# A change to a kernel

A Trainium2 kernel in raw Bass for eight cores. Each change is traced through the code before it is run; then its result is given, and at the end why.

## The inputs

From the reference program:

~~~python
kernel_name = 'mk_decoder_postln_d1_seqx_r8_474e57'
~~~

The reference program's inputs, by name, type and shape, before any split over the cores:

~~~text
x: float32 [8, 128, 512]
ctx_4096: float32 [8, 128, 512]
L0_attn_Wq: float32 [512, 512]
L0_attn_Wk: float32 [512, 128]
L0_attn_Wv: float32 [512, 128]
L0_attn_Wo: float32 [512, 512]
L0_xattn_Wq: float32 [512, 4096]
L0_xattn_Wk: float32 [512, 512]
L0_xattn_Wv: float32 [512, 512]
L0_xattn_Wo: float32 [4096, 512]
L0_ffn_gate_w: float32 [8, 512]
L0_ffn_base_w: float32 [512, 512]
L0_ffn_base_b: float32 [512]
L0_ffn_lora_A: float32 [8, 16, 512]
L0_ffn_lora_B: float32 [8, 512, 16]
~~~

## The kernel

This version passes the check below. Parts that the changes do not touch are left out, as marked.

~~~python
import itertools
from contextlib import ExitStack
import numpy as np
import concourse.bass as bass
from concourse import mybir
F32 = mybir.dt.float32
F32R = mybir.dt.float32r
BF16 = mybir.dt.bfloat16
U32 = mybir.dt.uint32
ALU = mybir.AluOpType
ACT = mybir.ActivationFunctionType
AX_X = mybir.AxisListType.X
NCORES = 8
P = 128
B, T, D = 8, 128, 512
C = D // P
H, KV, HD = 32, 8, 16
GS = H // KV
HALF = HD // 2
KD = KV * HD
NS = KV
QUAD = 2 * HD
XH, XG, XD = 32, 4, 128
HB = 4
QBLOCKS = XH // HB
BLOCK_G = XH // XG // HB
NU = XH // 2
XSCALE = float(XD) ** -0.5
KEYS = 2 * T
E, R, TOPK = 8, 16, 2
ER = E * R
SCALING = 2.0
EPS = 1e-5
MASKED = -1e30
BIAS_ROWS = 3
C_COS, C_SIN, C_NSIN, C_IOTA = 0, HD, HD + HALF, HD + 2 * HALF
C_N = C_IOTA + E
XK, XV = 0, 1
def q_block(b):
    return 2 + b if b < 3 else 2 * b
def o_block(b):
    return 5 + 2 * b if b < QBLOCKS - 2 else 2 + QBLOCKS + b
BASE = 2 + 2 * QBLOCKS
LORA = BASE + 1
NW = LORA + 1
AG = ER + E
RAWS, SPLITS = 4, 6
EARLY = 4
OUT_SLOTS = 4
OUT_HALVES = [0] + [2] * 6 + [1] * 5 + [3] * 3 + [2]
def decoder(nc, x, xt_in, context, sa_wq, sa_wkv, sa_wo, stream, lora, base_b, table, out):
    with ExitStack() as ctx:
        def sbuf(name, shape, dt=F32, scope=ctx):
            return scope.enter_context(nc.sbuf_tensor(name, shape, dt))
        def sem(name):
            return ctx.enter_context(nc.semaphore(name))
        bank = [ctx.enter_context(nc.psum_tensor(f"bank{i}", [P, 512], F32)) for i in range(8)]
        ident = sbuf("ident", [P, P])
        identb = sbuf("identb", [P, P], BF16)
        maskb = sbuf("maskb", [P, P], BF16)
        consts = sbuf("consts", [P, C_N])
        ones = sbuf("ones", [1, P])
        x1 = sbuf("x1", [P, D])
        y = sbuf("y", [P, D])
        xth = sbuf("xth", [P, C, T], F32R)
        xtl = sbuf("xtl", [P, C, T], F32R)
        stats = sbuf("stats", [P, 2, 6])
        meanvar = sbuf("meanvar", [P, 3, 2])
        rms = sbuf("rms", [P, 3, 3])
        squares = sbuf("squares", [P, 3])
        shift = sbuf("shift", [P, 1])
        eps = sbuf("eps", [P, 1])
        unread = sbuf("unread", [P, 6])
        raw = [sbuf(f"raw{i}", [P, C, D]) for i in range(RAWS)]
        wh = [sbuf(f"wh{i}", [P, C, D], F32R) for i in range(EARLY)]
        wl = [sbuf(f"wl{i}", [P, C, D], F32R) for i in range(EARLY)]
        cx_raw = sbuf("cx_raw", [P, C, T])
        cxh = sbuf("cxh", [P, C, T], F32R)
        cxl = sbuf("cxl", [P, C, T], F32R)
        kraw = sbuf("kraw", [P, D])
        kh = sbuf("kh", [P, XG, KEYS], F32R)
        kl = sbuf("kl", [P, XG, KEYS], F32R)
        vh = sbuf("vh", [P, 2, XG, XD], F32R)
        vl = sbuf("vl", [P, 2, XG, XD], F32R)
        sa = ExitStack()
        wkv = sbuf("wkv", [P, C, 2 * KD], F32, sa)
        wo = sbuf("wo", [P, C, D], F32, sa)
        xt = sbuf("xt", [P, C, T], F32, sa)
        rot2 = sbuf("rot2", [P, 4, H // 2, HD], F32, sa)
        qrot = sbuf("qrot", [P, 2, D // 2], F32, sa)
        kpad = sbuf("kpad", [P, 2, 2, NS // 2, 2, HD], F32, sa)
        qt = sbuf("qt", [P, C, T], F32, sa)
# ... lines 93 to 109 left out
        xp = sbuf("xp", [P, 2, 2, KEYS], F32, xa)
        xpth = sbuf("xpth", [P, 2, 2, 2 * T], F32R, xa)
        xptl = sbuf("xptl", [P, 2, 2, 2 * T], F32R, xa)
        xoh = sbuf("xoh", [P, OUT_SLOTS, 2 * T], F32R, xa)
        xol = sbuf("xol", [P, OUT_SLOTS, 2 * T], F32R, xa)
        xmax = sbuf("xmax", [P, 2, 2], F32, xa)
        xsum = sbuf("xsum", [P, 2, 2, 2], F32, xa)
# ... lines 117 to 136 left out
        wq_in = [sem(f"wq_in{part}") for part in range(4)]
        raw_in = [sem(f"raw_in{s}") for s in range(RAWS)]
        first_keys_in, first_values_in = sem("first_keys_in"), sem("first_values_in")
        bias_in, stored = sem("bias_in"), sem("stored")
        w_hi, w_hi_pool, w_split = sem("w_hi"), sem("w_hi_pool"), sem("w_split")
        xt_landed, k_ready, v_ready, q_ready = (sem(n) for n in ("xt_landed", "k_ready", "v_ready", "q_ready"))
        roped_k, roped_q, v_copied = sem("roped_k"), sem("roped_q"), sem("v_copied")
        kt_ready, kt_copied, qt_ready, qt_copied = (sem(n) for n in ("kt_ready", "kt_copied", "qt_ready", "qt_copied"))
        s_ready, max_set, exp_done = (sem(n) for n in ("s_ready", "max_set", "exp_done"))
        pt_ready, pt_copied, pt_copied_dve = (sem(n) for n in ("pt_ready", "pt_copied", "pt_copied_dve"))
        sum_ready, at_ready = sem("sum_ready"), sem("at_ready")
        at_copied, proj_ready = sem("at_copied"), sem("proj_ready")
        cx_hi, cx_split = sem("cx_hi"), sem("cx_split")
        x1_ready, x1t_ready, x1_hi, x1_split = (sem(n) for n in ("x1_ready", "x1t_ready", "x1_hi", "x1_split"))
        k_done, k_copied, kx_ready, k_hi, k_split = (sem(n) for n in ("k_done", "k_copied", "kx_ready", "k_hi", "k_split"))
        v_done, v_hi, v_split = sem("v_done"), sem("v_hi"), sem("v_split")
        xq_done, xq_copied, xqt_ready, xq_hi, xq_split = (
            sem(n) for n in ("xq_done", "xq_copied", "xqt_ready", "xq_hi", "xq_split"))
        xs_done, xmax_set, xexp_done, xp_normed = (sem(n) for n in ("xs_done", "xmax_set", "xexp_done", "xp_normed"))
        xpt_ready, xpt_hi, xpt_split = sem("xpt_ready"), sem("xpt_hi"), sem("xpt_split")
        xo_ready, xo_hi, xo_split, xout_done = (sem(n) for n in ("xo_ready", "xo_hi", "xo_split", "xout_done"))
        x2_ready, x2t_ready = sem("x2_ready"), sem("x2t_ready")
        x2t_copied = [sem(f"x2t_copied{a}") for a in range(2)]
        base_skip, bias_set = sem("base_skip"), sem("bias_set")
        std_set, std_ready, std_copied, spread_set = (sem(n) for n in ("std_set", "std_ready", "std_copied", "spread_set"))
        ag_ready, top_set, top_exp, wlow_set = (sem(n) for n in ("ag_ready", "top_set", "top_exp", "wlow_set"))
        lw_ready, lw_copied, ff_ready, out_set = (sem(n) for n in ("lw_ready", "lw_copied", "ff_ready", "out_set"))
        var_ready, sd_ready, ff_done, left_set = (sem(n) for n in ("var_ready", "sd_ready", "ff_done", "left_set"))
        dve_chain = sem("dve_chain")
        block = ctx.enter_context(nc.Block())
        QB, KEYB, VALB, QTB, KTB = bank[0:2], bank[6], bank[0], (bank[5], bank[1]), (bank[0], bank[6])
        SC, WO_ACC = bank[2:6], bank[7]
        KB, VB, KXB, X1B = (bank[4], bank[0]), bank[1], bank[2], (bank[3], bank[5])
        XS, XPT, XO, XQT, XQ, XY = bank[0:2], bank[2:4], bank[4], bank[5], bank[6], bank[7]
        WARM_START, WARM_NORM = 6, 6
        X2B, FFB, AGB, LWB, IDLE = bank[0:2], bank[2:4], bank[4], bank[5], bank[6]
        def PT(w):
            return bank[6] if w % 2 == 0 else bank[0]
        def SUM(c):
            return (bank[1] if c < C - 1 else bank[3])[:, 0:T]
        def AT(c):
            return bank[1][:, T:2 * T] if c < 2 else bank[2][:, 0:T] if c == 2 else bank[5][:, 0:T]
        DVE_WAVES = (1, 3, 5)
        ACT_WAVES = [w for w in range(NS) if w not in DVE_WAVES]
        def PT_COPIED(w):
            if w in DVE_WAVES:
                return pt_copied_dve, DVE_WAVES.index(w) + 1
            return pt_copied, ACT_WAVES.index(w) + 1
        def chunked(ap):
            return ap[:, :].rearrange("p (c n) -> p c n", c=C)
        def flat(ap):
            return ap.rearrange("p a b -> p (a b)")
        def raw_count(n):
            return 16 * (n // RAWS + 1)
        HALVES = [slice(a * (D // 2), (a + 1) * (D // 2)) for a in range(2)]
        def piece(tile, n, j):
            return tile[n % len(tile)][:, j, :]
        def base_rows(c):
            return raw[BASE % RAWS][:, c, :]
        def lora_rows():
            return flat(raw[LORA % RAWS][:])[:, 0:D]
        def gate_rows(c):
            return flat(raw[LORA % RAWS][:])[:, D + c * AG:D + (c + 1) * AG]
        PIECES = [(n, j) for n in range(BASE) for j in range(C)]
        POOL_PIECES = [(n, j) for n in (XK, XV) for j in range(C)]
        ACT_PIECES = [piece for piece in PIECES if piece not in POOL_PIECES]
        def piece_no(n, j):
            return n * C + j + 1
        def HIGH_SET(n, j):
            if (n, j) in POOL_PIECES:
                return w_hi_pool, POOL_PIECES.index((n, j)) + 1
            return w_hi, ACT_PIECES.index((n, j)) + 1
        @block.sync
        def _(sp):
            def query_weights(a, half):
                chunks = slice(half * C // 2, (half + 1) * C // 2)
                sp.dma_start(wq[:, a, chunks, :], sa_wq[a, :, chunks, :]).then_inc(wq_in[2 * a + half], 16)
            sp.dma_start(xt[:], xt_in).then_inc(xt_landed, 16)
            query_weights(0, 0)
            sp.dma_start(consts[:], table).then_inc(consts_in, 16)
            query_weights(0, 1)
            sp.dma_start(wkv[:, :, 0:KD], sa_wkv[:, :, 0:KD]).then_inc(wk_in, 16)
            sp.wait_ge(wq_in[0], 16)
            query_weights(1, 0)
            sp.wait_ge(wq_in[1], 16)
# ... lines 222 to 225 left out
            for n in range(NW):
# ... lines 227 to 233 left out
                elif n == XV:
                    sp.dma_start(wo[:], sa_wo).then_inc(wo_in, 16)
                    sp.dma_start(raw[n][:, 0:C // 2, :], stream[n][:, 0:C // 2, :]).then_inc(first_values_in, 16)
                    sp.dma_start(raw[n][:, C // 2:, :], stream[n][:, C // 2:, :]).then_inc(raw_in[n], 16)
                else:
                    sp.dma_start(raw[n % RAWS][:], stream[n]).then_inc(raw_in[n % RAWS], 16)
                if n == BASE:
# ... lines 241 to 247 left out
        def _(pool):
# ... lines 249 to 268 left out
            for n, j in PIECES:
                if (n, j) in POOL_PIECES:
                    if j < C // 2:
                        pool.wait_ge(first_keys_in if n == XK else first_values_in, 16)
                    else:
                        pool.wait_ge(raw_in[n], 16)
                    pool.tensor_copy(piece(wh, n, j), piece(raw, n, j)).then_inc(w_hi_pool, 1)
# ... lines 276 to 295 left out
        def _(pe):
            def transpose_blocks(dst, srcs):
                for j, s in enumerate(srcs):
                    last = pe.transpose(dst[:, j * P:(j + 1) * P], s, ident[:])
                return last
            def passes(lh, ll, rh, rl):
                return [(ll, rh), (lh, rl), (lh, rh)]
            def run(o, ops, first=True, last=True):
                for i, (l, r) in enumerate(ops):
                    mm = pe.matmul(o, l, r, start=(first and i == 0), stop=(last and i == len(ops) - 1),
                                   skip_group_check=True)
                return mm
            def times_block(sh, sl, n, chunks=range(C)):
                ops = []
                for c in chunks:
                    ops += passes(sh[:, c, :], sl[:, c, :], wh[n % SPLITS][:, c, :], wl[n % SPLITS][:, c, :])
                return ops
            def warm_up(n, unread_bank=bank[4]):
                column, row = (nc.const_aps.tensor(1.0, [P, width], BF16) for width in (1, 512))
                for _ in range(n):
                    pe.matmul(unread_bank[0:1, :], column, row, start=True, stop=True)
            def project_q(a, chunks):
                if a == 0 and chunks[0] == 0:
                    pe.wait_ge(xt_landed, 16)
                for c in chunks:
                    if c % (C // 2) == 0:
                        pe.wait_ge(wq_in[2 * a + c // (C // 2)], 16)
                    mm = pe.matmul(QB[a][:, 0:D // 2], xt[:, c, :], wq[:, a, c, :],
                                   start=(c == 0), stop=(c == C - 1), skip_group_check=True)
                    if c == C - 1:
                        mm.then_inc(q_ready, 1)
            def project_k():
                pe.wait_ge(wk_in, 16)
                for c in range(C):
                    mm = pe.matmul(KEYB[:, 0:KD], xt[:, c, :], wkv[:, c, 0:KD], start=(c == 0), stop=(c == C - 1),
                                   skip_group_check=True)
                mm.then_inc(k_ready, 1)
            def project_v():
                pe.wait_ge(wv_in, 16)
                pe.wait_ge(kt_copied, 1)
                for c in range(C):
                    mm = pe.matmul(VALB[:, 0:KD], xt[:, c, :], wkv[:, c, KD:2 * KD], start=(c == 0), stop=(c == C - 1),
                                   skip_group_check=True)
                mm.then_inc(v_ready, 1)
            def add_x(chunks):
                for c in chunks:
                    pe.matmul(WO_ACC[:, c * P:(c + 1) * P], xt[:, c, :], ident[:], start=(c == 0), stop=False,
                              skip_group_check=True)
            def transpose_k(half):
                pe.wait_ge(roped_k, half + 1)
                transpose_blocks(KTB[half], [kpad[:, half, e].rearrange("p r e d -> p (r e d)") for e in range(2)])\
                    .then_inc(kt_ready, 1)
            def transpose_q(half):
                pe.wait_ge(roped_q, half + 1)
                transpose_blocks(QTB[half], [qrot[:, half, j * P:(j + 1) * P] for j in range(2)]).then_inc(qt_ready, 1)
            def masked(waves):
                for w in waves:
                    if w >= NS // 2:
                        pe.wait_ge(exp_done, w - NS // 2 + 1)
                    elif w == NS // 2 - 1:
                        pe.wait_ge(qt_copied, 1)
                    pe.matmul(SC[w % (NS // 2)][:], identb[:], maskb[:].unsqueeze(1).to_broadcast([P, GS, T]),
                              start=True, stop=False, skip_group_check=True)
            def scores(half, slots):
                pe.wait_ge(kt_copied, half + 1)
                pe.wait_ge(qt_copied, half + 1)
                for j in range(2):
                    for r in slots:
                        rows = slice(r * QUAD, (r + 1) * QUAD)
                        mm = pe.matmul(SC[r][:, 2 * j * T:2 * (j + 1) * T], qt[rows, 2 * half + j, :], kt[rows, half, :],
                                       start=False, stop=(j == 1), skip_group_check=True)
                        if j == 1:
                            mm.then_inc(s_ready, 1)
            def transpose_probs(w):
                pe.wait_ge(exp_done, w + 1)
                if w == 0:
                    pe.wait_ge(kt_copied, 2)
                elif w == 1:
                    pe.wait_ge(v_copied, 1)
                elif w >= 2:
                    pe.wait_ge(*PT_COPIED(w - 2))
                transpose_blocks(PT(w), [probs[:, w % 2, j, :] for j in range(GS)]).then_inc(pt_ready, 1)
            def by_quadrant(o, c, stationary):
                for e in range(2):
                    for quad in range(4):
                        w, i = 2 * c + quad // 2, 2 * (quad % 2) + e
                        mm = pe.matmul(o[quad * QUAD:(quad + 1) * QUAD, 0:T], stationary(w, (1 - e) * HD),
                                       pt[:, w % 4, i, :], start=(e == 0), stop=(e == 1), skip_group_check=True)
                return mm
            def weigh_values(c):
# ... lines 386 to 398 left out
            def project_out(c):
                pe.wait_ge(at_copied, c + 1)
                if c == 0:
                    pe.wait_ge(wo_in, 16)
                mm = pe.matmul(WO_ACC[:], attn_t[:, c, :], wo[:, c, :], start=False, stop=(c == C - 1),
                               skip_group_check=True)
                if c == C - 1:
                    mm.then_inc(proj_ready, 1)
            def project_keys(src, chunks=range(C)):
                for c in chunks:
                    if src == 0:
                        if c == 0:
                            pe.wait_ge(exp_done, NS - 1)
                        pe.wait_ge(cx_split, 1)
                        pe.wait_ge(w_split, piece_no(XK, c))
                    else:
                        pe.wait_ge(x1_split, 2)
                    mm = run(KB[src][:], times_block(*((cxh, cxl), (xth, xtl))[src], XK, (c,)), c == 0, c == C - 1)
                    if c == C - 1:
                        mm.then_inc(k_done, 1)
            def project_values(src, chunks=range(C)):
                for c in chunks:
                    if src == 0:
                        if c == 0:
                            pe.wait_ge(at_copied, C)
                        pe.wait_ge(w_split, piece_no(XV, c))
                    elif c == 0:
                        pe.wait_ge(v_split, 1)
                    mm = run(VB[:], times_block(*((cxh, cxl), (xth, xtl))[src], XV, (c,)), c == 0, c == C - 1)
                    if c == C - 1:
                        mm.then_inc(v_done, 1)
            def transpose_keys(src):
                pe.wait_ge(k_copied, src + 1)
                if src == 0:
                    pe.wait_ge(at_copied, C)
                else:
                    pe.wait_ge(k_split, 1)
                transpose_blocks(KXB, [kraw[:, g * XD:(g + 1) * XD] for g in range(XG)]).then_inc(kx_ready, 1)
            def transpose_x1():
                for a in range(2):
                    pe.wait_ge(x1_ready, a + 1)
                    transpose_blocks(X1B[a], [x1[:, c * P:(c + 1) * P] for c in (2 * a, 2 * a + 1)]).then_inc(x1t_ready, 1)
            def project_queries(b, halves=(0, 1)):
                n = q_block(b)
                for half in halves:
                    pe.wait_ge(w_split, piece_no(n, 2 * half + 1))
                    if half == 0:
                        if b == 0:
                            pe.wait_ge(x1_split, 2)
                            pe.wait_ge(at_copied, C)
                        else:
                            pe.wait_ge(xq_copied, b)
                    mm = run(XQ[:], times_block(xth, xtl, n, range(2 * half, 2 * half + 2)), half == 0, half == 1)
                    if half == 1:
                        mm.then_inc(xq_done, 1)
            def transpose_queries(b):
                pe.wait_ge(xq_copied, b + 1)
                if b >= 1:
                    pe.wait_ge(xq_split, b)
                transpose_blocks(XQT, [qraw[:, j * XD:(j + 1) * XD] for j in range(HB)]).then_inc(xqt_ready, 1)
            def cross_scores(u):
                b, g = u // 2, u // 2 // BLOCK_G
                if u % 2 == 0:
                    pe.wait_ge(xq_split, b + 1)
                if u == 0:
                    pe.wait_ge(k_split, 2)
                elif u == 1:
                    pe.wait_ge(v_split, 2)
                else:
                    pe.wait_ge(xp_normed, u - 1)
                for j in range(2):
                    h = 2 * (u % 2) + j
                    mm = run(XS[u % 2][:, j * KEYS:(j + 1) * KEYS],
                             passes(xqh[:, b % 2, h, :], xql[:, b % 2, h, :], kh[:, g, :], kl[:, g, :]))
                mm.then_inc(xs_done, 1)
            def cross_transpose(u):
                pe.wait_ge(xp_normed, u + 1)
                if u >= 2:
                    pe.wait_ge(xpt_split, u - 1)
                transpose_blocks(XPT[u % 2], [xp[:, u % 2, j, s * T:(s + 1) * T] for s in range(2) for j in range(2)])\
                    .then_inc(xpt_ready, 1)
            def cross_values(u):
                g = u // 2 // BLOCK_G
                pe.wait_ge(xpt_hi, u + 1)
                if u >= 1:
                    pe.wait_ge(xo_split, u)
                ops = []
                for s in range(2):
                    ops += [(vl[:, s, g, :], xpth[:, u % 2, s, :]), (vh[:, s, g, :], xpth[:, u % 2, s, :])]
                run(XO[:, 0:2 * T], ops, True, False)
                pe.wait_ge(xpt_split, u + 1)
                run(XO[:, 0:2 * T], [(vh[:, s, g, :], xptl[:, u % 2, s, :]) for s in range(2)], False, True)\
                    .then_inc(xo_ready, 1)
            def cross_out(u, heads=(0, 1)):
                n, slot = o_block(u // 2), u % OUT_SLOTS
                pe.wait_ge(xo_hi, u + 1)
                if u % 2 == 0:
                    pe.wait_ge(w_split, piece_no(n, C - 1))
                high, low = [], []
                for j in heads:
                    cols, h = slice(j * T, (j + 1) * T), 2 * (u % 2) + j
                    high += [(xoh[:, slot, cols], wl[n % SPLITS][:, h, :]), (xoh[:, slot, cols], wh[n % SPLITS][:, h, :])]
                    low += [(xol[:, slot, cols], wh[n % SPLITS][:, h, :])]
                run(XY[:], high, (u, heads[0]) == (0, 0), False)
                pe.wait_ge(xo_split, u + 1)
                mm = run(XY[:], low, False, (u, heads[-1]) == (NU - 1, 1))
                if heads[-1] == 1:
                    mm.then_inc(xout_done, 1)
            next_half = itertools.count()
            def cross_outs(count):
                while count:
                    u, j = divmod(next(next_half), 2)
                    if j == 0 and count >= 2:
                        next(next_half)
                        cross_out(u)
                        count -= 2
                    else:
                        cross_out(u, (j,))
                        count -= 1
            warm_up(WARM_START)
            pe.wait_ge(made, 5)
            masked(range(NS // 2 - 1))
            project_q(0, (0, 1))
            add_x((0, 1))
            project_q(0, (2, 3))
            add_x((2, 3))
            project_k()
            transpose_q(0)
            project_q(1, (0,))
            masked((NS // 2 - 1,))
            transpose_k(0)
            project_q(1, (1,))
            scores(0, range(NS // 2))
            transpose_k(1)
            project_q(1, (2, 3))
# ... lines 534 to 542 left out
            masked((6, 7))
            scores(1, (2, 3))
            transpose_probs(4)
            weigh_values(1)
            transpose_probs(5)
            project_out(0)
            transpose_probs(6)
            transpose_probs(7)
            weigh_values(2)
            weigh_values(3)
            project_out(1)
            project_out(2)
            project_out(3)
            project_keys(0)
            project_values(0, (0,))
            transpose_x1()
            project_values(0, (1, 2, 3))
            project_keys(1)
            transpose_keys(0)
            project_queries(0)
            transpose_keys(1)
            project_values(1, (0,))
            transpose_queries(0)
            project_values(1, (1, 2, 3))
            cross_scores(0)
            project_queries(1)
            cross_scores(1)
            for u in range(NU):
                b = u // 2 + 2
                if u == 0:
                    cross_transpose(0)
                if u % 2 == 0 and b - 1 < QBLOCKS:
                    transpose_queries(b - 1)
                if 1 <= u < NU - 1:
                    cross_scores(u + 1)
                if u == NU - 1:
                    cross_outs(2)
                if u >= 1:
                    cross_transpose(u)
                if b < QBLOCKS:
                    project_queries(b, (u % 2,))
                cross_outs(OUT_HALVES[u])
                cross_values(u)
                if u == NU - 1:
                    pe.matmul(XY[:], ident[:], x1[:], start=False, stop=False, skip_group_check=True)
            cross_outs(2)
            pe.wait_ge(xpt_split, NU)
            pe.wait_ge(raw_in[LORA % RAWS], raw_count(LORA))
            pe.wait_ge(base_skip, C)
            warm_up(WARM_NORM, IDLE)
            for a in range(2):
                pe.wait_ge(x2_ready, a + 1)
                transpose_blocks(X2B[a], [x1[:, c * P:(c + 1) * P] for c in (2 * a, 2 * a + 1)]).then_inc(x2t_ready, 1)
            for c in range(C):
                if c % 2 == 0:
                    pe.wait_ge(x2t_copied[c // 2], 1)
                mm = pe.matmul(AGB[:, 0:AG], x2t[:, c, :], gate_rows(c), start=(c == 0), stop=(c == C - 1))
            mm.then_inc(ag_ready, 1)
            for c in range(C):
                if c == C - 1:
                    pe.wait_ge(wlow_set, 1)
                    pe.transpose(LWB[:, 0:T], wlow[:], ident[:]).then_inc(lw_ready, 1)
                for a in range(2):
                    pe.matmul(FFB[a][:, 0:D // 2], x2t[:, c, :], base_rows(c)[:, HALVES[a]], start=(c == 0), stop=False,
                              skip_group_check=True)
            pe.wait_ge(std_set, 1)
            pe.transpose(IDLE[0:BIAS_ROWS, 0:T], std_cols[:].bitcast(F32), ident[:]).then_inc(std_ready, 1)
            pe.wait_ge(lw_copied, 1)
            for a in range(2):
                pe.matmul(FFB[a][:, 0:D // 2], lw[:], lora_rows()[:, HALVES[a]], start=False, stop=False,
                          skip_group_check=True)
            pe.wait_ge(std_copied, 1)
            pe.wait_ge(bias_set, 6)
            for a in range(2):
                pe.matmul(FFB[a][:, 0:D // 2], std_rows[:], bias_rows[:, HALVES[a]], start=False, stop=True,
                          skip_group_check=True).then_inc(ff_ready, 1)
        @block.scalar
        def _(act):
            pieces = iter(ACT_PIECES)
            def copy(o, i, scale=1.0):
                return act.activation(o, i, ACT.Copy, scale=scale)
            def weights_high(count):
                for _ in range(count):
                    n, j = next(pieces, (None, None))
                    if n is None:
                        return
                    if j == 0:
                        act.wait_ge(raw_in[n % RAWS], raw_count(n))
                        if n == EARLY:
                            act.wait_ge(proj_ready, 1)
                        if n >= SPLITS:
                            act.wait_ge(*LAST_USE(n - SPLITS))
                    copy(piece(wh, n, j), piece(raw, n, j)).then_inc(w_hi, 1)
            def LAST_USE(n):
                if n == XK:
                    return k_done, 2
                if n == XV:
                    return v_done, 2
                for b in range(QBLOCKS):
                    if n == q_block(b):
                        return xq_done, b + 1
                    if n == o_block(b):
                        return xout_done, 2 * b + 2
            def exponentials(g):
                act.wait_ge(max_set, g + 1)
                if g >= 2:
                    act.wait_ge(pt_ready, g - 1)
                for i in range(GS):
                    last = act.activation(probs[:, g % 2, i, :], SC[g % len(SC)][:, i * T:(i + 1) * T], ACT.Exp,
                                          bias=smax[:, g % len(SC), i:i + 1])
                last.then_inc(exp_done, 1)
            def keys_in_blocks():
                for half in range(2):
                    act.wait_ge(kt_ready, half + 1)
                    copy(kt[:, half, :], KTB[half][:, 0:2 * T]).then_inc(kt_copied, 1)
            def queries_scaled(half):
                act.wait_ge(qt_ready, half + 1)
                copy(qt[:, 2 * half:2 * half + 2, :], QTB[half][:, 0:2 * T].rearrange("p (c n) -> p c n", c=2), HD ** -0.5)\
                    .then_inc(qt_copied, 1)
            def probs_copy(g):
                act.wait_ge(pt_ready, g + 1)
                if g >= 4:
                    act.wait_ge(at_ready, g // 2 - 1)
                copy(pt[:, g % 4], chunked(PT(g))).then_inc(pt_copied, 1)
            def keys_copy(src):
                act.wait_ge(k_done, src + 1)
                if src == 1:
                    act.wait_ge(kx_ready, 1)
                copy(kraw[:], KB[src][:]).then_inc(k_copied, 1)
            def keys_high(src):
                act.wait_ge(kx_ready, src + 1)
                copy(kh[:, :, src * T:(src + 1) * T], chunked(KXB)).then_inc(k_hi, 1)
            def values_high(src):
                act.wait_ge(v_done, src + 1)
                copy(vh[:, src], chunked(VB)).then_inc(v_hi, 1)
            def queries_copy(b):
                act.wait_ge(xq_done, b + 1)
                if b >= 1:
                    act.wait_ge(xqt_ready, b)
                copy(qraw[:], XQ[:], XSCALE).then_inc(xq_copied, 1)
            def queries_high(b):
                act.wait_ge(xqt_ready, b + 1)
                if b >= 2:
                    act.wait_ge(xs_done, 2 * (b - 1))
                copy(xqh[:, b % 2], chunked(XQT)).then_inc(xq_hi, 1)
            def cross_exp(u):
                act.wait_ge(xmax_set, u + 1)
                for j in range(2):
                    s = XS[u % 2][:, j * KEYS:(j + 1) * KEYS]
                    last = act.activation(s, s, ACT.Exp, bias=xmax[:, u % 2, j:j + 1],
                                          accum_out=xsum[:, u % 2, 0, j:j + 1])
                last.then_inc(xexp_done, 1)
            def cross_pt_high(u):
                act.wait_ge(xpt_ready, u + 1)
                if u >= 2:
                    act.wait_ge(xo_ready, u - 1)
                copy(xpth[:, u % 2], XPT[u % 2][:, :].rearrange("p (s n) -> p s n", s=2)).then_inc(xpt_hi, 1)
            brought = iter(range(6))
            def bring_table(function):
                i = next(brought)
                act.activation(unread[:, i:i + 1], eps[:], function)
            def deviation(k):
                act.wait_ge(var_ready, k + 1)
                act.activation(rms[:, k, 0:1], meanvar[:, k, 1:2], ACT.Sqrt, bias=eps[:] if k < 2 else spread[:, 2:3])\
                    .then_inc(sd_ready, 1)
            def rows_high(banks, ready, done):
                for a in range(2):
                    act.wait_ge(ready, a + 1)
                    copy(xth[:, 2 * a:2 * a + 2, :], banks[a][:, 0:2 * T].rearrange("p (c n) -> p c n", c=2)).then_inc(done, 1)
            act.wait_ge(made, 13)
            bring_table(ACT.Exp)
            queries_scaled(0)
            keys_in_blocks()
            exponentials(0)
            exponentials(1)
            probs_copy(0)
            exponentials(2)
            exponentials(3)
            probs_copy(2)
            exponentials(4)
            exponentials(5)
            probs_copy(4)
            exponentials(6)
            exponentials(7)
            probs_copy(6)
            probs_copy(7)
            bring_table(ACT.Sqrt)
            weights_high(4)
            deviation(0)
            weights_high(2)
            keys_copy(0)
            rows_high(X1B, x1t_ready, x1_hi)
            weights_high(2)
            values_high(0)
            bring_table(ACT.Exp)
            weights_high(2)
            keys_high(0)
            keys_copy(1)
# ... lines 741 to 750 left out
            weights_high(1)
            for u in range(NU):
                b = u // 2 + 2
                if u == 0:
# ... lines 755 to 757 left out
                if u >= 1:
                    cross_pt_high(u)
                if u + 1 < NU:
                    cross_exp(u + 1)
                if u % 2 == 1 and b < QBLOCKS:
# ... lines 763 to 785 left out
        def _(dve):
            chain = [0]
            def link(ins):
                chain[0] += 1
                ins.then_inc(dve_chain, 1)
                dve.wait_ge(dve_chain, chain[0])
            def low(o, whole, high):
                return dve.tensor_tensor(o, whole, high.bitcast(F32), ALU.subtract)
            def rotate(src, heads, part, beside):
                v, r1 = (t.rearrange("p (h d) -> p h d", h=heads) for t in (src, beside))
                r2 = rot2[:, part, 0:heads, :]
                cos = consts[:, C_COS:C_COS + HD].unsqueeze(1).to_broadcast([P, heads, HD])
                nsin = consts[:, C_NSIN:C_NSIN + HALF].unsqueeze(1).to_broadcast([P, heads, HALF])
                sin = consts[:, C_SIN:C_SIN + HALF].unsqueeze(1).to_broadcast([P, heads, HALF])
                dve.tensor_tensor(r1, v, cos, ALU.mult)
                dve.tensor_tensor(r2[:, :, 0:HALF], v[:, :, HALF:], nsin, ALU.mult)
                link(dve.tensor_tensor(r2[:, :, HALF:], v[:, :, 0:HALF], sin, ALU.mult))
                return r1, r2
            def rope_k(half):
                r1, r2 = rotate(KEYB[:, half * KD // 2:(half + 1) * KD // 2], KV // 2, 2 + half, KEYB[:, 2 * KD + half * KD // 2:2 * KD + (half + 1) * KD // 2])
                for e in range(2):
                    last = dve.tensor_tensor(kpad[:, half, e, :, e, :], r1, r2, ALU.add)
                last.then_inc(roped_k, 1)
            def rope_q(half):
                dve.wait_ge(q_ready, half + 1)
                r1, r2 = (r.rearrange("p (r j e) d -> p r j (e d)", r=NS // 2, j=2)
                          for r in rotate(QB[half][:, 0:D // 2], H // 2, half, QB[half][:, D // 2:D]))
                dve.tensor_tensor(qrot[:, half].rearrange("p (j r n) -> p r j n", j=2, r=NS // 2), r1, r2, ALU.add)\
                    .then_inc(roped_q, 1)
            def values_in_blocks():
                dve.wait_ge(v_ready, 1)
                dve.tensor_copy(vpad[:, :, HD:2 * HD], VALB[:, 0:KD].rearrange("p (g d) -> p g d", g=KV))\
                    .then_inc(v_copied, 1)
            def queries_scaled(half):
                dve.wait_ge(qt_ready, half + 1)
                dve.tensor_scalar(qt[:, 2 * half:2 * half + 2, :], QTB[half][:, 0:2 * T].rearrange("p (c n) -> p c n", c=2),
                                  HD ** -0.5, None, ALU.mult).then_inc(qt_copied, 1)
            def probs_copy(g):
                dve.wait_ge(pt_ready, g + 1)
                if g >= 4:
                    dve.wait_ge(at_ready, g // 2 - 1)
                dve.tensor_copy(pt[:, g % 4], chunked(PT(g))).then_inc(pt_copied_dve, 1)
            def negated_maximum(g):
                dve.wait_ge(s_ready, g + 1)
                if g >= len(SC):
                    dve.wait_ge(exp_done, g - len(SC) + 1)
                dve.tensor_reduce(smax[:, g % len(SC), :], chunked(SC[g % len(SC)]), AX_X, ALU.max, negate=True)\
                    .then_inc(max_set, 1)
            def attn_normalized(c):
                dve.wait_ge(sum_ready, c + 1)
                if c < 2:
                    dve.wait_ge(at_ready, c + 1)
                link(dve.reciprocal(share_of[:, c % 2, :], SUM(c)))
                dve.wait_ge(at_ready, c + 1)
                dve.tensor_tensor(attn_t[:, c, :], AT(c), share_of[:, c % 2, :], ALU.mult).then_inc(at_copied, 1)
            def moments(k, sources, ready=None):
                for a, src in enumerate(sources):
                    if ready:
                        dve.wait_ge(ready, a + 1)
                    last = dve.bn_stats(stats[:, a, :], src)
                link(last)
                dve.bn_aggr(meanvar[:, k, :], stats[:, 0:len(sources), :]).then_inc(var_ready, 1)
                dve.wait_ge(var_ready, k + 1)
            def inverse_deviation(k, added=EPS, total=None):
                root, r, inverse = rms[:, k, 0:1], rms[:, k, 1:2], rms[:, k, 2:3]
                total = inverse if total is None else total
                link(dve.tensor_scalar(total, meanvar[:, k, 1:2], added, None, ALU.add))
                link(dve.reciprocal(inverse, total))
                dve.wait_ge(sd_ready, k + 1)
                dve.tensor_scalar(r, root, inverse, -0.5, ALU.mult, ALU.mult)
                link(dve.tensor_scalar(squares[:, k:k + 1], root, inverse, root, ALU.mult, ALU.mult))
                link(dve.tensor_scalar(r, squares[:, k:k + 1], -3.0, r, ALU.add, ALU.mult))
            def normalized(k, o, src):
                return dve.tensor_scalar(o, src, meanvar[:, k, 0:1], rms[:, k, 1:2], ALU.subtract, ALU.mult)
            def layer_norm(k, src, done):
                moments(k, (src[:],))
                inverse_deviation(k)
                for a in range(2):
                    normalized(k, x1[:, HALVES[a]], src[:, HALVES[a]]).then_inc(done, 1)
            def centre(k, src, done):
                moments(k, (src[:],))
                for a in range(2):
                    dve.tensor_scalar(x1[:, HALVES[a]], src[:, HALVES[a]], meanvar[:, k, 0:1], None, ALU.subtract)\
                        .then_inc(done, 1)
            def deviation_columns(k):
                total, std, scaled_eps = (spread[:, i:i + 1] for i in range(3))
                dve.tensor_scalar(scaled_eps, total, EPS, None, ALU.mult).then_inc(spread_set, 1)
                link(dve.tensor_scalar(std, total, rms[:, k, 1:2], None, ALU.mult))
                link(dve.tensor_copy(std_cols[:, 0:2], std.to_broadcast([P, 2])))
                dve.tensor_scalar(std_cols[:, 2:3], std, std_cols[:, 0:1].bitcast(F32), None, ALU.subtract).then_inc(std_set, 1)
            def rows_low(banks, high, done):
                for a in range(2):
                    dve.wait_ge(high, a + 1)
                    s = slice(2 * a, 2 * a + 2)
                    low(xtl[:, s, :], banks[a][:, 0:2 * T].rearrange("p (c n) -> p c n", c=2), xth[:, s, :]).then_inc(done, 1)
            def keys_low(src):
                dve.wait_ge(k_hi, src + 1)
                s = slice(src * T, (src + 1) * T)
                low(kl[:, :, s], chunked(KXB), kh[:, :, s]).then_inc(k_split, 1)
            def values_low(src):
                dve.wait_ge(v_hi, src + 1)
                low(vl[:, src], chunked(VB), vh[:, src]).then_inc(v_split, 1)
            def queries_low(b):
                dve.wait_ge(xq_hi, b + 1)
                low(xql[:, b % 2], chunked(XQT), xqh[:, b % 2]).then_inc(xq_split, 1)
            def cross_max(u):
                dve.wait_ge(xs_done, u + 1)
                if u >= 2:
                    dve.wait_ge(xexp_done, u - 1)
                dve.tensor_reduce(xmax[:, u % 2, :], XS[u % 2][:, :].rearrange("p (j k) -> p j k", j=2), AX_X, ALU.max,
                                  negate=True).then_inc(xmax_set, 1)
            def cross_norm(u):
                dve.wait_ge(xexp_done, u + 1)
                if u >= 2:
                    dve.wait_ge(xpt_ready, u - 1)
                link(dve.reciprocal(xsum[:, u % 2, 1, :], xsum[:, u % 2, 0, :]))
                for j in range(2):
                    last = dve.tensor_scalar(xp[:, u % 2, j, :], XS[u % 2][:, j * KEYS:(j + 1) * KEYS],
                                             xsum[:, u % 2, 1, j:j + 1], None, ALU.mult)
                last.then_inc(xp_normed, 1)
            def cross_pt_low(u):
                dve.wait_ge(xpt_hi, u + 1)
                low(xptl[:, u % 2], XPT[u % 2][:, :].rearrange("p (s n) -> p s n", s=2), xpth[:, u % 2]).then_inc(xpt_split, 1)
            def split_out(u):
                dve.wait_ge(xo_ready, u + 1)
                if u >= OUT_SLOTS:
                    dve.wait_ge(xout_done, u - OUT_SLOTS + 1)
                dve.tensor_copy(xoh[:, u % OUT_SLOTS], XO[:, 0:2 * T]).then_inc(xo_hi, 1)
                dve.wait_ge(xo_hi, u + 1)
                low(xol[:, u % OUT_SLOTS], XO[:, 0:2 * T], xoh[:, u % OUT_SLOTS]).then_inc(xo_split, 1)
            dve.wait_ge(made, 6)
            dve.wait_ge(consts_in, 16)
            rope_q(0)
            dve.wait_ge(k_ready, 1)
            rope_k(0)
            rope_k(1)
            negated_maximum(0)
            negated_maximum(1)
            rope_q(1)
            values_in_blocks()
            negated_maximum(2)
            queries_scaled(1)
            negated_maximum(3)
            probs_copy(1)
            negated_maximum(4)
            negated_maximum(5)
            attn_normalized(0)
            probs_copy(3)
            negated_maximum(6)
            negated_maximum(7)
            attn_normalized(1)
            probs_copy(5)
            attn_normalized(2)
            attn_normalized(3)
            dve.wait_ge(proj_ready, 1)
            layer_norm(0, WO_ACC, x1_ready)
            rows_low(X1B, x1_hi, x1_split)
            values_low(0)
            keys_low(0)
            keys_low(1)
            queries_low(0)
            cross_max(0)
            values_low(1)
            cross_norm(0)
            cross_max(1)
            cross_pt_low(0)
            queries_low(1)
            cross_norm(1)
            for u in range(1, NU):
                split_out(u - 1)
                if u + 1 < NU:
                    cross_max(u + 1)
                if u % 2 == 0 and u // 2 + 1 < QBLOCKS:
                    queries_low(u // 2 + 1)
                cross_pt_low(u)
                if u + 1 < NU:
                    cross_norm(u + 1)
            split_out(NU - 1)
            dve.wait_ge(xout_done, NU)
            centre(1, XY, x2_ready)
            dve.wait_ge(x2t_ready, 2)
            dve.tensor_copy(x2t[:, 2:4, :], X2B[1][:, 0:2 * T].rearrange("p (c n) -> p c n", c=2)).then_inc(x2t_copied[1], 1)
            inverse_deviation(1, total=spread[:, 0:1])
            dve.wait_ge(ag_ready, 1)
            link(dve.max(top[:], AGB[:, ER:AG]))
            dve.tensor_tensor(share[:, 0:1], top[:, 1:2], top[:, 0:1], ALU.subtract).then_inc(top_set, 1)
            link(dve.max_index(topi[:], top[:], AGB[:, ER:AG]))
            link(dve.tensor_copy(topf[:], topi[:, 0:TOPK]))
            for i in range(TOPK):
                last = dve.tensor_scalar(gates[:, i], consts[:, C_IOTA:C_IOTA + E], topf[:, i:i + 1], None, ALU.is_equal)
            link(last)
            dve.wait_ge(top_exp, 1)
            dve.tensor_scalar(share[:, 2:3], share[:, 1:2], 1.0, 1.0 / SCALING, ALU.add, ALU.mult)
            link(dve.scalar_tensor_tensor(gates[:, 2], gates[:, 1], share[:, 1:2], gates[:, 0], ALU.mult, ALU.add))
            link(dve.reciprocal(share[:, 3:4], share[:, 2:3]))
            dve.scalar_tensor_tensor(wlow[:].rearrange("p (e r) -> p e r", e=E),
                                     AGB[:, 0:ER].rearrange("p (e r) -> p e r", e=E), share[:, 3:4],
                                     gates[:, 2].unsqueeze(2).to_broadcast([P, E, R]), ALU.mult, ALU.mult)\
                .then_inc(wlow_set, 1)
            deviation_columns(1)
            moments(2, [b[:, 0:D // 2] for b in FFB], ff_ready)
            inverse_deviation(2, added=spread[:, 2:3])
            dve.scalar_tensor_tensor(shift[:], meanvar[:, 2, 0:1], -1.0, rms[:, 2, 1:2], ALU.mult, ALU.mult)\
                .then_inc(ff_done, 1)
            normalized(2, y[:, HALVES[0]], FFB[0][:, 0:D // 2]).then_inc(left_set, 1)
def _rows_by_chunk(w):
    return np.ascontiguousarray(w.reshape(-1, P, w.shape[1]).transpose(1, 0, 2))
def _stream(wq, wk, wv, wo, base_w):
    blocks = {XK: _rows_by_chunk(wk), XV: _rows_by_chunk(wv), BASE: _rows_by_chunk(base_w.T)}
    for b in range(QBLOCKS):
        blocks[q_block(b)] = _rows_by_chunk(wq[:, b * HB * XD:(b + 1) * HB * XD])
        blocks[o_block(b)] = _rows_by_chunk(wo[b * HB * XD:(b + 1) * HB * XD, :])
    return np.stack([blocks[n] for n in range(LORA)])
def _table():
    inv = (1.0 / np.float32(500000.0) ** (np.arange(0, HD, 2, dtype=np.float32) / np.float32(HD))).astype(np.float32)
    angle = np.arange(T, dtype=np.float32)[:, None] * inv[None, :]
    cos, sin = np.cos(angle), np.sin(angle)
    iota = np.broadcast_to(np.arange(E, dtype=np.float32), (T, E))
    return np.ascontiguousarray(np.concatenate([cos, cos, sin, -sin, iota], axis=1).astype(np.float32))
def kernel(x, ctx_4096, L0_attn_Wq, L0_attn_Wk, L0_attn_Wv, L0_attn_Wo, L0_xattn_Wq, L0_xattn_Wk, L0_xattn_Wv,
# ... lines 1006 to 1022 left out
    maps = [{"x": np.ascontiguousarray(x[b]), "xt": _rows_by_chunk(x[b].T), "context": _rows_by_chunk(context[b].T),
             **shared} for b in range(NCORES)]
    nc = bacc.Bacc("TRN2", target_bir_lowering=False, num_devices=NCORES)
    args = [nc.dram_tensor(f"in_{n}", maps[0][n].shape, F32, kind="ExternalInput").ap()
            for n in ("x", "xt", "context", "wq", "wkv", "wo", "stream", "lora", "base_b", "table")]
    o = nc.dram_tensor("out", (T, D), F32, kind="ExternalOutput").ap()
# ... lines 1029 to 1032 left out
~~~

## The check

Each version is built for the chip and then run in the instruction-level simulator with its race detector on. The run must end, and the outputs must be finite and agree with the reference within bounds. A version can fail by a data race, a semaphore race, a deadlock, NaN or inf, wrong values, a read of memory that it has not written, or a refusal by the build. The simulator fills memory that was never written with NaN and refuses most reads of bytes that still belong to an earlier tile.

## Change 1, to the kernel above

~~~diff
--- before.py
+++ after.py
@@ -47,7 +47,8 @@
 RAWS, SPLITS = 4, 6
 EARLY = 4
 OUT_SLOTS = 4
-OUT_HALVES = [0] + [2] * 6 + [1] * 5 + [3] * 3 + [2]
+OUT_HALVES = [0] * 2 + [2] * 6 + [1, 1, 2, 1] + [3] * 3 + [2]
+PAIRED = NU - 2
 def decoder(nc, x, xt_in, context, sa_wq, sa_wkv, sa_wo, stream, lora, base_b, table, out):
     with ExitStack() as ctx:
         def sbuf(name, shape, dt=F32, scope=ctx):
@@ -176,6 +177,10 @@
             return (bank[1] if c < C - 1 else bank[3])[:, 0:T]
         def AT(c):
             return bank[1][:, T:2 * T] if c < 2 else bank[2][:, 0:T] if c == 2 else bank[5][:, 0:T]
+        def XO_READY(u):
+            return xo_ready, u // 2 + 1 if u < PAIRED else PAIRED // 2 + u - PAIRED + 1
+        def XO_HALF(u):
+            return XO[:, (u % 2) * 2 * T:(u % 2 + 1) * 2 * T]
         DVE_WAVES = (1, 3, 5)
         ACT_WAVES = [w for w in range(NS) if w not in DVE_WAVES]
         def PT_COPIED(w):
@@ -479,16 +484,16 @@
                     .then_inc(xpt_ready, 1)
             def cross_values(u):
                 g = u // 2 // BLOCK_G
+                units, o = (slice(0, 2), XO[:]) if u < PAIRED else (slice(u % 2, u % 2 + 1), XO_HALF(u))
                 pe.wait_ge(xpt_hi, u + 1)
-                if u >= 1:
-                    pe.wait_ge(xo_split, u)
+                if u >= 2:
+                    pe.wait_ge(xo_split, u - 1)
                 ops = []
                 for s in range(2):
-                    ops += [(vl[:, s, g, :], xpth[:, u % 2, s, :]), (vh[:, s, g, :], xpth[:, u % 2, s, :])]
-                run(XO[:, 0:2 * T], ops, True, False)
+                    ops += [(vl[:, s, g, :], xpth[:, units, s, :]), (vh[:, s, g, :], xpth[:, units, s, :])]
+                run(o, ops, True, False)
                 pe.wait_ge(xpt_split, u + 1)
-                run(XO[:, 0:2 * T], [(vh[:, s, g, :], xptl[:, u % 2, s, :]) for s in range(2)], False, True)\
-                    .then_inc(xo_ready, 1)
+                run(o, [(vh[:, s, g, :], xptl[:, units, s, :]) for s in range(2)], False, True).then_inc(xo_ready, 1)
             def cross_out(u, heads=(0, 1)):
                 n, slot = o_block(u // 2), u % OUT_SLOTS
                 pe.wait_ge(xo_hi, u + 1)
@@ -582,7 +587,8 @@
                 if b < QBLOCKS:
                     project_queries(b, (u % 2,))
                 cross_outs(OUT_HALVES[u])
-                cross_values(u)
+                if u % 2 == 1 or u >= PAIRED:
+                    cross_values(u)
                 if u == NU - 1:
                     pe.matmul(XY[:], ident[:], x1[:], start=False, stop=False, skip_group_check=True)
             cross_outs(2)
@@ -695,7 +701,7 @@
             def cross_pt_high(u):
                 act.wait_ge(xpt_ready, u + 1)
                 if u >= 2:
-                    act.wait_ge(xo_ready, u - 1)
+                    act.wait_ge(*XO_READY(u - 2))
                 copy(xpth[:, u % 2], XPT[u % 2][:, :].rearrange("p (s n) -> p s n", s=2)).then_inc(xpt_hi, 1)
             brought = iter(range(6))
             def bring_table(function):
@@ -907,12 +913,12 @@
                 dve.wait_ge(xpt_hi, u + 1)
                 low(xptl[:, u % 2], XPT[u % 2][:, :].rearrange("p (s n) -> p s n", s=2), xpth[:, u % 2]).then_inc(xpt_split, 1)
             def split_out(u):
-                dve.wait_ge(xo_ready, u + 1)
+                dve.wait_ge(*XO_READY(u))
                 if u >= OUT_SLOTS:
                     dve.wait_ge(xout_done, u - OUT_SLOTS + 1)
-                dve.tensor_copy(xoh[:, u % OUT_SLOTS], XO[:, 0:2 * T]).then_inc(xo_hi, 1)
+                dve.tensor_copy(xoh[:, u % OUT_SLOTS], XO_HALF(u)).then_inc(xo_hi, 1)
                 dve.wait_ge(xo_hi, u + 1)
-                low(xol[:, u % OUT_SLOTS], XO[:, 0:2 * T], xoh[:, u % OUT_SLOTS]).then_inc(xo_split, 1)
+                low(xol[:, u % OUT_SLOTS], XO_HALF(u), xoh[:, u % OUT_SLOTS]).then_inc(xo_split, 1)
             dve.wait_ge(made, 6)
             dve.wait_ge(consts_in, 16)
             rope_q(0)
@@ -952,7 +958,8 @@
             queries_low(1)
             cross_norm(1)
             for u in range(1, NU):
-                split_out(u - 1)
+                if u >= 2:
+                    split_out(u - 2 if u <= PAIRED else u - 1)
                 if u + 1 < NU:
                     cross_max(u + 1)
                 if u % 2 == 0 and u // 2 + 1 < QBLOCKS:
@@ -960,6 +967,8 @@
                 cross_pt_low(u)
                 if u + 1 < NU:
                     cross_norm(u + 1)
+                if u == PAIRED:
+                    split_out(PAIRED - 1)
             split_out(NU - 1)
             dve.wait_ge(xout_done, NU)
             centre(1, XY, x2_ready)
~~~

### Trace

**Step 1. The diff, hunk by hunk.**
- `OUT_HALVES` becomes 0,0, six 2s, 1,1,2,1, three 3s, 2; `PAIRED = NU - 2` = 14.
- `XO_READY(u)` maps a unit to an `xo_ready` count; `XO_HALF(u)` picks columns 0:256 or 256:512 of `XO` (bank 4).
- `cross_values` takes both slots of `xpth`/`xptl` and all of `XO` when u < 14, otherwise one slot and one half; its `xo_split` wait drops from u to u - 1.
- The PE loop calls it only for odd u or u >= 14.
- `cross_pt_high` and `split_out` wait on `XO_READY`; `split_out` reads `XO_HALF`.
- The DVE loop runs `split_out(u - 2)` up to u = 14, `split_out(13)` at the end of trip 14, and `split_out(14)` in trip 15.

**Step 2. The projection schedule.** The list has 2 + 6 + 4 + 3 + 1 = 16 entries summing to 0 + 12 + 5 + 9 + 2 = 28. The extra `cross_outs(2)` at u = 15 and the final one give 32 halves, which is 16 units. Cumulative halves are 12 after u = 7, 17 after u = 11, then 20, 23 and 26 after u = 12, 13 and 14. So trip 14 handles (11, head 1) and unit 12, trip 15 handles unit 13 and then unit 14, and the tail handles unit 15. The `start` flag stays with unit 0 and the `stop` with unit 15.

**Step 3. Operand legality.** `xpth` is `[P, 2, 2, 256]`, so `xpth[:, 0:2, s, :]` is `[P, 2, 256]`, or 512 moving columns, against 512 fp32 outputs in one 2 KiB bank. That is exactly the limit the Trainium skill's PSUM page gives. A 3-D moving operand into a 2-D output already appears in `masked`. Both units of a pair share g: u = 1 gives 0 for units 0 and 1, and u = 13 gives 3 for units 12 and 13. Even units sit in slot 0 and columns 0:256, as `XO_HALF` expects.

**Step 4. The `xo_ready` counts.** Increments come from u = 1, 3, ..., 13 (values 1 to 7), then 14 (8) and 15 (9). `XO_READY(0)` and `XO_READY(1)` give 1, `XO_READY(12)` and `XO_READY(13)` give 7, `XO_READY(14)` gives 8 and `XO_READY(15)` gives 9. All increments are the PE's in program order, so no wait can be met by the wrong one.

**Step 5. Can a `xpth` or `xptl` slot be overwritten early?** `cross_pt_high(2)` waits for 1, `cross_pt_high(4)` for 2 and `cross_pt_high(15)` for 7, each being the product that last read that slot. `cross_pt_low(u)` follows `xpt_hi >= u + 1`, so it inherits the order. Both slots are also filled before a paired read: at u = 3 the waits are `xpt_hi >= 4` and `xpt_split >= 4`.

**Step 6. Deadlock on the printed lines?**
- Trip 2: the DVE's `split_out(0)` needs 1, given by PE trip 1, whose `xpt_split >= 2` comes from DVE trip 1.
- Trip 3: `cross_values(3)` needs `xo_split >= 2`, and `split_out(1)` is first in DVE trip 3, before `cross_pt_low(3)`.
- Slot reuse: `split_out(12)` needs `xout_done >= 9`, and unit 8 ends in PE trip 12. `split_out(13)` needs 10, and unit 9 also ends there. `split_out(15)` needs 12, and unit 11 ends in trip 14.
- Trip 14: unit 12 needs `xo_split >= 13`, and `split_out(12)` opens DVE trip 14.

No cycle shows. The ACT lines that place later `weights_high` calls (in `kernel`'s body) are left out, so their waits on `xout_done` cannot be placed; they are not counted either way.

**Step 7. Bank 4 in the paired trips.** `cross_values(3)` rewrites the whole bank after `xo_split >= 2`, so both halves of the earlier pair have been read. At u = 13 the wait is 12, covering units 0 to 11. Both are ordered.

**Step 8. Bank 4 at u = 15.** `cross_values(15)` itself waits only for `xo_split >= 14`, while `split_out(14)` reads the other half. The question is whether a matmul can run during that read. Earlier in PE trip 15, `cross_out(14)` executes `pe.wait_ge(xo_split, u + 1)`, which is 15. That line closes this place.

**Step 9. Bank 4 at u = 14.** `cross_values(14)` writes `XO_HALF(14)`, columns 0:256, after `xo_split >= 13`, which covers units 0 to 12 only. Unit 13 lies in columns 256:512 of the same bank, on the same partitions, and is read by `split_out(13)`, placed last in DVE trip 14.

Is there another PE wait for 14? The trip's projections reach only unit 12, so the highest is 13. Unit 13's projection comes in trip 15, after `cross_values(14)`.

Is the opposite order forced? `split_out(13)` waits for `XO_READY(13)` = 7, set by `cross_values(13)`, not 8, and for `xout_done >= 10`, reached in PE trip 12. Ahead of it, `cross_norm(15)` needs `xexp_done >= 16`, which follows `cross_scores(15)`, early in PE trip 14. None of these follows the matmuls of `cross_values(14)`.

So the four high matmuls and the two low ones are unordered with the copy and the subtraction of unit 13. The low pair is released by `cross_pt_low(14)`, shortly before the DVE reaches that read.

**Step 10. Does disjointness of columns save it?** No byte is shared, and the `start` clears only written bits, so unit 13's data stays. The PSUM page, however, says that TensorE writing and VectorE reading one bank × quadrant collide even at disjoint columns, and that the guard must be by bank. The passing code follows this: `attn_normalized` waits for `at_ready` before reading `SUM(c)` exactly when `AT(c)` shares bank 1.

**Step 11. Weighing.** Counts, shapes and printed waits hold elsewhere, and u = 15 is saved by the projection of unit 14. The one fault found is the PE write of unit 14 against the DVE read of unit 13 in bank 4, with no semaphore between them in either direction. The forecast is a PSUM bank conflict reported as a data race. The remaining doubt is whether the detector judges by bank or only by bytes.

Verdict before the run: it fails with a data race (chance of passing: 12 in 100).

### Result

The version failed with a data race.

~~~text
PsumBankConflict: PSUM bank conflict (core 0): DVE READ(bank4) and the earlier PE WRITE(bank4) both use PSUM bank 4, partitions 0-31, and nothing orders them: the earlier instruction is PE instruction #628 and engine DVE is only synchronized with PE instructions through #613.
Prior Instruction I-1179 :  PE Matmult out=[dt.float32@bank4_set:[[512, 128], [1, 256]]] in=[dt.float32r@xptl_set+256:[[1024, 128], [1, 256]], dt.float32r@vh_set+896:[[1024, 128], [1, 128]]] start_tensor_calc=False stop_tensor_calc=True tile_size=(128, 128) tile_position=(0, 0)  update:S[xo_ready]++1
Current Instruction I-1963 : DVE TensorCopy wait:S[xout_done]>=10 out=[dt.float32r@xoh_set+256:[[1024, 128], [1, 256]]] in=[dt.float32@bank4_set+256:[[512, 128], [1, 256]]]  update:S[xo_hi]++1
~~~

## Trying a fix

Step 9 found this fault. PE #628 is the second low matmul of `cross_values(14)`, with `xptl_set+256`, `vh_set+896` and `xo_ready`. The DVE copy from `bank4_set+256`, behind `xout_done>=10`, is `split_out(13)`. The PE must wait for `xo_split` 14 before unit 14's first matmul.

~~~diff
--- before.py
+++ after.py
@@ -488,5 +488,5 @@
                 pe.wait_ge(xpt_hi, u + 1)
                 if u >= 2:
-                    pe.wait_ge(xo_split, u - 1)
+                    pe.wait_ge(xo_split, u if u >= PAIRED else u - 1)
                 ops = []
                 for s in range(2):
~~~

Unit 14 now waits for 14 and unit 15 for 15, so every earlier read of bank 4 has ended. The risk is a deadlock at u = 14, but `split_out(13)` needs only `xo_ready` 7, `xout_done` 10 and, through `cross_norm(15)`, scores issued earlier in PE trip 14. Unit 15's count is already required by `cross_out(14)`. The paired trips keep their counts. A later fault hidden by this one remains possible, mainly around left-out ACT lines, but seems unlikely. Chance of passing: 90 in 100.

The patched version passed the check.

The run confirms the wait and the absence of a deadlock; no chip ran it. The patch cures the fault. It gives up the overlap of unit 14's product with unit 13's split, while the pairing stays. Unit 15's raised count adds no order. "must wait" is too strong: another free bank would serve. "needs only" is false: `cross_pt_low(14)`, ahead of `split_out(13)`, needs `cross_transpose(14)`, also earlier in PE trip 14.

## Why change 1 failed

In the first kernel `pe.wait_ge(xo_split, u)` stood before each rewrite of the bank from u = 1 on, so the unit before had been read.

The rule, in the message and the Trainium skill's PSUM page, is that engines must be ordered by bank × quadrant, even at disjoint columns. The page reports an error status and wrong reads when such accesses overlap in time, so a run on a chip would be exposed to both (not run).

The trace in hindsight. The forecast was right, and by the true cause. Steps 9 and 10 decided it, and both hold. Recounted: 28 listed halves plus 2 plus 2 make 32; the `xo_ready` values 7, 8 and 9; `xout_done` 9, 10 and 12; and step 8's wait of 15 in `cross_out(14)`, ahead of `cross_values(15)`. The result settles the doubt in step 11: the detector judges by bank, as columns 0:256 and 256:512 share no byte. Step 6 left the omitted ACT calls uncounted; the failure does not rest on them, and the patched version ran to its end with them. Step 6 is wrong about where they stand: the ACT program is the function under `@block.scalar` in `decoder`, not in `kernel`'s body. No second fault showed.

To carry over. When two units are packed into halves of one PSUM bank, check that every TensorE write to one half is ordered, in one direction or the other, with every VectorE or ScalarE access to the other half in the same quadrants, above all where a paired scheme changes to single units.
